# A change to a kernel

A Trainium2 kernel in Tile for eight cores. Each change is traced through the code before it is run; then its result is given, and at the end why.

## The inputs

From the reference program:

~~~python
kernel_name = 'mk_xattn_ffn_d2_seqx_r4_718905'
~~~

The reference program's inputs, by name, type and shape, before any split over the cores:

~~~text
x: bfloat16 [8, 512, 256]
ctx_1024: bfloat16 [8, 64, 256]
L0_ffn_gamma: bfloat16 [256]
L0_ffn_beta: bfloat16 [256]
L0_ffn_w_q: bfloat16 [2048, 256]
L0_ffn_keys: bfloat16 [8, 64, 2, 128]
L0_ffn_key_in: bfloat16 [4096, 256]
L0_ffn_key_out: bfloat16 [4096, 256]
L1_xattn_ln_media_w: bfloat16 [256]
L1_xattn_ln_media_b: bfloat16 [256]
L1_xattn_ln_lat_w: bfloat16 [256]
L1_xattn_ln_lat_b: bfloat16 [256]
L1_xattn_Wq: bfloat16 [256, 512]
L1_xattn_Wk: bfloat16 [256, 512]
L1_xattn_Wv: bfloat16 [256, 512]
L1_xattn_Wout: bfloat16 [512, 256]
L1_ffn_weight: bfloat16 [256, 256]
~~~

## The kernel

This version passes the check below.

~~~python
import ml_dtypes
import numpy as np
import concourse.bass as bass
from concourse import mybir
BF = mybir.dt.bfloat16
F32 = mybir.dt.float32
FR = mybir.dt.float32r
I32 = mybir.dt.int32
AF = mybir.ActivationFunctionType
ALU = mybir.AluOpType
AX = mybir.AxisListType
PSUM = bass.MemoryType.PSUM
RG = [list(range(8))]
LNEXP = "natural_log_exp_and_others"
def input_shard_spec():
    ax = ("core_a", "core_b", "hbm")
    return {"x": (ax, None, None), "ctx_1024": (ax, None, None)}
def bc(ap, dim, n):
    a = ap.unsqueeze(dim)
    shape = list(a.shape)
    shape[dim] = n
    return a.broadcast_to(shape)
def make_consts():
    bf = ml_dtypes.bfloat16
    ident = np.eye(128, dtype=np.float32)
    mask8 = ((np.arange(128)[:, None] // 16) == np.arange(8)[None, :]).astype(np.float32)
    cc = np.arange(32)
    typ, hd = cc // 16, (cc % 16) // 2
    w32 = np.where((typ[:, None] == 0) & (typ[None, :] == 1) & (hd[:, None] == hd[None, :]), -32768.0, 0.0)
    w32q = np.zeros((4, 32, 4, 32), np.float32)
    for q in range(4):
        w32q[q, :, q, :] = w32
    ii = np.zeros((4, 32, 2, 32), np.float32)
    ii[0:2, :, 0] = np.eye(32)
    ii[2:4, :, 1] = np.eye(32)
    sel = np.zeros((2, 8, 8, 128), np.float32)
    for h in range(8):
        sel[:, h, h] = 1.0
    cst = np.concatenate([ident, mask8, ii.reshape(128, 64), w32q.reshape(128, 128)], axis=1).astype(bf)
    iota = np.tile(np.arange(64, dtype=np.int32), (128, 1))
    return cst, sel.reshape(16, 1024).astype(bf), iota
def kernel(tc, ins, outs):
    nc = tc.nc
    cst, sel, iota = make_consts()
    c_const = nc.inline_tensor(cst, name="c_const")
    c_sel = nc.inline_tensor(sel, name="c_sel")
    c_iota = nc.inline_tensor(iota, name="c_iota")
    with (
        tc.tile_pool(name="c", bufs=1) as cp,
        tc.tile_pool(name="ps", bufs=1, space=PSUM) as pp,
        tc.manual_schedule(),
    ):
        body(tc, ins, outs[0], cp, pp, c_const, c_sel, c_iota)
def body(tc, ins, out, cp, pp, c_const, c_sel, c_iota):
    nc = tc.nc
    V, A, G, T = nc.vector, nc.scalar, nc.gpsimd, nc.tensor
    dma = nc.sync.dma_start
    def ps2(name):
        return pp.tile([128, 1024], F32, tag="b2", bufs=3, name=name)
    def ps1(name, dt=F32):
        return pp.tile([128, 512 if dt is F32 else 1024], dt, tag="s", bufs=2, name=name)
    def open_pool(name, **kw):
        p = tc.tile_pool(name=name, bufs=1, **kw)
        return p, p.__enter__()
    def close(p):
        p.__exit__(None, None, None)
    xb = cp.tile([128, 4, 256], BF, name="xb")
    cst = cp.tile([128, 328], BF, name="cst")
    sel_t = cp.tile([128, 8, 128], BF, name="sel_t")
    iota = cp.tile([128, 64], I32, name="iota")
    ctx2 = cp.tile([128, 256], BF, name="ctx2")
    vrow = cp.tile([12, 128], BF, name="vrow")
    x1 = cp.tile([128, 4, 256], F32, name="x1")
    idf = cp.tile([128, 128], FR, name="idf")
    vec = cp.tile([128, 12], F32, name="vec")
    wout = cp.tile([128, 4, 256], BF, name="wout")
    wfr = [cp.tile([128, 2, 512], FR, name=f"wfr{i}") for i in range(3)]
    ternT = cp.tile([128, 2, 256], BF, name="ternT")
    sc = cp.tile([128, 4], F32, name="sc")
    ones = cp.tile([128, 128], F32, name="ones")
    cn2 = cp.tile([128, 2, 128], FR, name="cn2")
    kTc = cp.tile([128, 4, 128], FR, name="kTc")
    vv = cp.tile([128, 5, 8, 65], BF, name="vv")
    epst = cp.tile([128, 1], F32, name="epst")
    warm = cp.tile([128, 512], BF, name="warm")
    mhalf = cp.tile([128, 4], F32, name="mhalf")
    idb = cst[:, 0:128]
    m8 = cst[:, 128:136]
    ii_bias = cst[:, 136:168]
    ii_thr = cst[:, 168:200]
    w32q = cst[:, 200:328].rearrange("p (q c) -> p q c", q=4)
    ffn, fp = open_pool("ffn")
    kout = fp.tile([128, 64, 256], BF, name="kout", offset=0)
    p0 = fp.tile([128, 8, 512], FR, name="p0", offset=0)
    z0 = fp.tile([128, 4, 256], FR, name="z0", offset=16384)
    zT = fp.tile([128, 2, 512], FR, name="zT", offset=20480)
    bd = fp.tile([128, 2, 8, 64], FR, name="bd", offset=24576)
    bdv = fp.tile([128, 8, 2, 16], FR, name="bdv", offset=28672)
    Gt = fp.tile([128, 256, 64], BF, name="Gt", offset=32768)
    kin = fp.tile([128, 32, 256], BF, name="kin", offset=32768)
    wq = fp.tile([128, 16, 256], BF, name="wq", offset=49152)
    keys = fp.tile([128, 4, 256], BF, name="keys", offset=57344)
    keysT = fp.tile([128, 2, 8, 64], BF, name="keysT", offset=59392)
    u = fp.tile([128, 4, 256], BF, name="u", offset=61440)
    mid1, m1 = open_pool("mid1")
    kinT = m1.tile([128, 2, 32, 2, 64], BF, name="kinT", offset=0)
    E = m1.tile([128, 128, 64], BF, name="E", offset=0)
    Mtok = m1.tile([128, 2, 1024], BF, name="Mtok", offset=16384)
    Mb = m1.tile([128, 2, 64, 32], BF, name="Mb", offset=20480)
    uT = m1.tile([128, 2, 512], BF, name="uT", offset=28672)
    xnT = m1.tile([128, 2, 512], BF, name="xnT", offset=30720)
    early, ep = open_pool("early")
    wst = [ep.tile([128, 2, 512], BF, name=f"wst{i}") for i in range(3)]
    w3 = ep.tile([128, 2, 256], BF, name="w3")
    tp = ep.tile([128, 512], BF, name="tp")
    tn = ep.tile([128, 512], BF, name="tn")
    cn = ep.tile([64, 256], FR, name="cn")
    A.dma_start(out=cst[:], in_=c_const[:, :])
    dma(out=xb[:], in_=ins["x"][0].rearrange("(p q) d -> p q d", q=4))
    dma(out=ctx2[0:64, :], in_=ins["ctx_1024"][0])
    dma(out=ctx2[64:128, :], in_=ins["ctx_1024"][0])
    A.dma_start(out=keys[:], in_=ins["L0_ffn_keys"].rearrange("(a h) k p e -> (h k) a (p e)", h=2))
    dma(out=w3[:], in_=ins["L1_ffn_weight"].rearrange("(a p) n -> p a n", p=128))
    dma(out=wq[:], in_=ins["L0_ffn_w_q"].rearrange("(a p) d -> p a d", p=128))
    kiv = ins["L0_ffn_key_in"].rearrange("(x yp y) d -> yp x y d", yp=2, y=32)
    for yq in range(2):
        for yp in range(2):
            dma(out=kin[64 * yp : 64 * yp + 64, 16 * yq : 16 * yq + 16], in_=kiv[yp][:, 16 * yq : 16 * yq + 16])
    for i, nm in enumerate(["L0_ffn_gamma", "L0_ffn_beta", "L1_xattn_ln_media_w", "L1_xattn_ln_media_b", "L1_xattn_ln_lat_w", "L1_xattn_ln_lat_b"]):
        G.dma_start(out=vrow[2 * i : 2 * i + 2, :], in_=ins[nm].rearrange("(a p) -> a p", p=128))
    dma(out=iota[:], in_=c_iota[:, :])
    for g in range(2):
        dma(out=sel_t[64 * g : 64 * g + 8], in_=c_sel[8 * g : 8 * g + 8, :].rearrange("a (h f) -> a h f", h=8))
    for i, nm in enumerate(["L1_xattn_Wq", "L1_xattn_Wk", "L1_xattn_Wv"]):
        dma(out=wst[i][:], in_=ins[nm].rearrange("(a p) n -> p a n", p=128))
    dma(out=wout[:], in_=ins["L1_xattn_Wout"].rearrange("(a p) n -> p a n", p=128))
    def rstd_pool(var_ap, n, nm):
        r = cp.tile([128, 4], F32, name=nm)
        G.tensor_scalar(out=r[:, :n], in0=var_ap, scalar1=1e-5, scalar2=None, op0=ALU.add)
        G.tensor_tensor(out=r[:, :n], in0=r[:, :n], in1=mhalf[:, :n], op=ALU.pow)
        return r
    def rstd_act(var_ap, n, nm):
        l = cp.tile([128, 2], F32, name=nm + "l")
        r = cp.tile([128, 2], F32, name=nm + "r")
        A.activation(out=l[:, :n], in_=var_ap, func=AF.Ln, bias=epst[:, 0:1])
        A.activation(out=r[:, :n], in_=l[:, :n], func=AF.Exp, scale=-0.5)
        return r
    def stats(src, q, mv, st):
        V.bn_stats(out=st[:, q, :], in_=src)
        V.bn_aggr(out=mv[:, q, :], in_=st[:, q, :])
    V.memset(warm[:], 1.0)
    pwarm = ps2("pwarm")
    for i in range(15):
        T.matmul(pwarm[:, 0:512], lhsT=warm[:, 0:128], rhs=warm[:], start=True, stop=True)
    V.memset(ones[:], 1.0)
    V.memset(epst[:], 1e-5)
    V.memset(mhalf[:], -0.5)
    V.memset(vv[:, 0:4, :, 64:65], 1.0)
    V.memset(vv[64:128, 4], 0.0)
    V.memset(vv[0:64, 4, :, 64:65], 1.0)
    cmv = cp.tile([128, 2], F32, name="cmv")
    V.memset(cmv[:], 1.0)
    G.memset(bdv[:].bitcast(F32), 0.0)
    V.tensor_copy(idf[:], idb)
    st0 = cp.tile([128, 4, 6], F32, name="st0")
    mv0 = cp.tile([128, 4, 2], F32, name="mv0")
    r0 = []
    for q in range(4):
        stats(xb[:, q, :], q, mv0, st0)
        r0.append(rstd_pool(mv0[:, q, 1:2], 1, f"r0{q}"))
    pc = ps1("pc", BF)
    for dc in range(2):
        T.transpose(pc[:, 64 * dc : 64 * dc + 64], ctx2[0:64, 128 * dc : 128 * dc + 128], idb[0:64, 0:64])
    for dc in range(2):
        V.tensor_tensor(out=bd[:, dc], in0=bc(pc[:, 64 * dc : 64 * dc + 64], 1, 8), in1=bc(m8, 2, 64), op=ALU.mult)
    for q in range(4):
        V.tensor_scalar(out=z0[:, q, :], in0=xb[:, q, :], scalar1=mv0[:, q, 0:1], scalar2=r0[q][:, 0:1], op0=ALU.subtract, op1=ALU.mult)
    for dc in range(2):
        pz = ps1("pz")
        for q in range(4):
            T.matmul(pz[:, 128 * q : 128 * q + 128], lhsT=z0[:, q, 128 * dc : 128 * dc + 128], rhs=idf[:], start=True, stop=True)
        V.tensor_copy(zT[:, dc, :], pz[:])
    for hh in range(4):
        pt = ps2("pS0")
        for i in range(2):
            hp = 2 * hh + i
            dc, hl = hp // 4, hp % 4
            T.matmul(pt[:, 512 * i : 512 * i + 512], lhsT=bd[:, dc, 2 * hl : 2 * hl + 2, :].rearrange("p a k -> p (a k)"), rhs=zT[:, dc, :], start=True, stop=True)
        A.activation(out=p0[:, 2 * hh : 2 * hh + 2, :].rearrange("p a t -> p (a t)"), in_=pt[:], func=AF.Silu)
    cv = ctx2[:].rearrange("p (a h e) -> p a h e", h=2, e=16)
    for h2 in range(2):
        V.tensor_copy(bdv[64 * h2 : 64 * h2 + 64, :, h2, :], cv[64 * h2 : 64 * h2 + 64, :, h2, :])
    pkk = pp.tile([128, 2, 512], BF, tag="s", bufs=2, name="pkk")
    for p in range(2):
        for a in range(4):
            T.transpose(pkk[:, p, 128 * a : 128 * a + 128], keys[:, a, 128 * p : 128 * p + 128], idb)
    V.tensor_copy(keysT[:].rearrange("p a b c -> p (a b c)"), pkk[:].rearrange("p a b -> p (a b)"))
    cst_ = cp.tile([64, 6], F32, name="cst_")
    V.bn_stats(out=cst_[:], in_=ctx2[0:64, :])
    V.bn_aggr(out=cmv[0:64, :], in_=cst_[:])
    rc = rstd_pool(cmv[:, 1:2], 1, "rc")
    V.tensor_scalar(out=cn[:], in0=ctx2[0:64, :], scalar1=cmv[0:64, 0:1], scalar2=rc[0:64, 0:1], op0=ALU.subtract, op1=ALU.mult)
    pv_ = ps1("pv_", BF)
    T.transpose(pv_[:, 0:12], vrow[0:12, :], idb[0:12, 0:12])
    V.tensor_copy(vec[:], pv_[:, 0:12])
    for dc in range(2):
        pm = ps2("pm")
        for p in range(2):
            for h in range(8):
                T.matmul(pm[:, 512 * p + 64 * h : 512 * p + 64 * h + 64], lhsT=wq[:, 8 * p + h, 128 * dc : 128 * dc + 128], rhs=keysT[:, p, h, :], start=True, stop=True)
        V.tensor_copy(Mtok[:, dc, :], pm[:])
    def kin_quarter(i, eng):
        pk = pp.tile([128, 2, 8, 128], BF, tag="b2", bufs=3, name="pk")
        for dc in range(2):
            for y in range(8):
                T.transpose(pk[:, dc, y, :], kin[:, 8 * i + y, 128 * dc : 128 * dc + 128], idb)
        eng(kinT[:, :, 8 * i : 8 * i + 8].rearrange("p d a b c -> p d (a b c)"), pk[:].rearrange("p d a b -> p d (a b)"))
    st1 = cp.tile([128, 4, 6], F32, name="st1")
    mv1 = cp.tile([128, 4, 2], F32, name="mv1")
    r1 = []
    for q in range(4):
        pa = ps1("pa")
        for hp in range(8):
            T.matmul(pa[:, 32 * hp : 32 * hp + 32], lhsT=p0[:, hp, 128 * q : 128 * q + 128], rhs=bdv[:, hp].rearrange("p a e -> p (a e)"), start=True, stop=True)
        V.tensor_tensor(out=x1[:, q, :], in0=pa[:, 0:256], in1=xb[:, q, :], op=ALU.add)
        stats(x1[:, q, :], q, mv1, st1)
        r1.append(rstd_pool(mv1[:, q, 1:2], 1, f"r1{q}"))
        if q < 2:
            kin_quarter(q, A.copy)
    for q in range(4):
        V.tensor_scalar(out=u[:, q, :], in0=x1[:, q, :], scalar1=mv1[:, q, 0:1], scalar2=r1[q][:, 0:1], op0=ALU.subtract, op1=ALU.mult)
    bst = cp.tile([128, 2, 6], F32, name="bst")
    bmv = cp.tile([128, 2, 2], F32, name="bmv")
    pu = ps1("pu", BF)
    for dc in range(2):
        for q in range(4):
            T.transpose(pu[:, 512 * dc + 128 * q : 512 * dc + 128 * q + 128], u[:, q, 128 * dc : 128 * dc + 128], idb)
    for dc in range(2):
        V.bn_stats(out=bst[:, dc, :], in_=pu[:, 512 * dc : 512 * dc + 512])
        V.bn_aggr(out=bmv[:, dc, :], in_=bst[:, dc, :])
        V.scalar_tensor_tensor(out=bmv[:, dc, 1:2], in0=bmv[:, dc, 0:1], scalar=bmv[:, dc, 0:1], in1=bmv[:, dc, 1:2], op0=ALU.mult, op1=ALU.add)
    A.copy(uT[:].rearrange("p a t -> p (a t)"), pu[:])
    ball = cp.tile([128, 8, 4], F32, name="ball")
    with tc.collective(replica_groups=RG, shared_outs=[ball[:]], sems=1) as ch:
        (recv,) = ch.sems
        inc = ch.remote_dma_broadcast_einops(ball[:], bmv[:].rearrange("p a b -> p (a b)"), remote_sem=recv, repeat="R p f -> S p R f")
        ch.wait_inc(recv, inc, acquire=[ball[:]])
    kin_quarter(2, V.tensor_copy)
    kin_quarter(3, V.tensor_copy)
    def gelu_chunk(c):
        pg = ps2("pg")
        for yl in range(4):
            y = 4 * c + yl
            for dc in range(2):
                for z in range(2):
                    T.matmul(pg[64 * z : 64 * z + 64, 256 * yl : 256 * yl + 256], lhsT=kinT[:, dc, y % 32, y // 32, :], rhs=uT[:, dc, 256 * z : 256 * z + 256], start=dc == 0, stop=dc == 1)
        A.activation(out=Gt[:, :, 4 * c : 4 * c + 4].rearrange("p t y -> p y t"), in_=pg[:].rearrange("p (y t) -> p y t", t=256), func=AF.Gelu)
    G.tensor_copy(kout[:, 0, 0:1], ball[:, 0, 0:1])
    kov = ins["L0_ffn_key_out"].rearrange("(x y) d -> x y d", y=64)
    for yq in range(2):
        for z in range(2):
            dma(out=kout[64 * z : 64 * z + 64, 32 * yq : 32 * yq + 32], in_=kov[:, 32 * yq : 32 * yq + 32])
    for c in range(4):
        gelu_chunk(c)
    gm = cp.tile([128, 8], F32, name="gm")
    ab = cp.tile([128, 4], F32, name="ab")
    V.tensor_reduce(out=gm[:, 0:4].rearrange("p (b a) -> p a b", b=2), in_=ball[:].rearrange("p r (a b) -> p a b r", b=2), op=ALU.add, axis=AX.X)
    V.scalar_tensor_tensor(out=gm[:, 4:6], in0=gm[:, 0:2], scalar=1.0 / 64.0, in1=gm[:, 0:2], op0=ALU.mult, op1=ALU.mult)
    V.scalar_tensor_tensor(out=gm[:, 4:6], in0=gm[:, 2:4], scalar=0.125, in1=gm[:, 4:6], op0=ALU.mult, op1=ALU.subtract)
    rb = rstd_pool(gm[:, 4:6], 2, "rb")
    V.tensor_tensor(out=ab[:, 0:2], in0=rb[:, 0:2], in1=vec[:, 0:2], op=ALU.mult)
    V.scalar_tensor_tensor(out=ab[:, 2:4], in0=gm[:, 0:2], scalar=0.125, in1=ab[:, 0:2], op0=ALU.mult, op1=ALU.mult)
    V.tensor_tensor(out=ab[:, 2:4], in0=vec[:, 2:4], in1=ab[:, 2:4], op=ALU.subtract)
    for dc in range(2):
        V.tensor_scalar(out=xnT[:, dc, :], in0=uT[:, dc, :], scalar1=ab[:, dc : dc + 1], scalar2=ab[:, 2 + dc : 3 + dc], op0=ALU.mult, op1=ALU.add)
    def fold_mb(dc, ty):
        mv_ = Mtok[:, dc, :].rearrange("p (a h k) -> p k a h", a=2, h=8)
        G.tensor_copy(Mb[:, dc, :, 16 * ty : 16 * ty + 16].rearrange("p k (h r) -> p k h r", r=2), bc(mv_[:, :, 1 - ty, :], 3, 2))
    def prep_tail():
        sabs = cp.tile([128, 2], F32, name="sabs")
        w3f = w3[:].rearrange("p a b -> p (a b)")
        V.tensor_reduce(out=sabs[:, 0:1], in_=w3f, op=ALU.add, axis=AX.X, apply_absolute_value=True)
        psc = ps1("psc")
        T.matmul(psc[:, 0:1], lhsT=ones[:], rhs=sabs[:, 0:1], start=True, stop=True)
        for dc in range(2):
            T.matmul(psc[:, 64 * dc + 64 : 64 * dc + 128], lhsT=cn[:, 128 * dc : 128 * dc + 128], rhs=idf[0:64, 0:64], start=True, stop=True)
        V.tensor_scalar(out=sc[:, 0:1], in0=psc[:, 0:1], scalar1=1.0 / 65536.0, scalar2=1e-5, op0=ALU.mult, op1=ALU.max)
        for dc in range(2):
            V.tensor_scalar(out=cn2[:, dc, :].rearrange("p (a f) -> p a f", a=2), in0=bc(psc[:, 64 * dc + 64 : 64 * dc + 128], 1, 2), scalar1=vec[:, 4 + dc : 5 + dc], scalar2=vec[:, 6 + dc : 7 + dc], op0=ALU.mult, op1=ALU.add)
        V.tensor_scalar(out=sc[:, 1:2], in0=sc[:, 0:1], scalar1=0.5, scalar2=None, op0=ALU.mult)
        V.tensor_scalar(out=sc[:, 2:3], in0=sc[:, 0:1], scalar1=-0.5, scalar2=None, op0=ALU.mult)
        V.tensor_scalar(out=tp[:], in0=w3f, scalar1=sc[:, 1:2], scalar2=None, op0=ALU.is_gt)
        V.tensor_scalar(out=tn[:], in0=w3f, scalar1=sc[:, 2:3], scalar2=None, op0=ALU.is_lt)
        V.tensor_tensor(out=tp[:], in0=tp[:], in1=tn[:], op=ALU.subtract)
        pw = ps1("pw", BF)
        for a in range(2):
            for dc in range(2):
                T.transpose(pw[:, 256 * dc + 128 * a : 256 * dc + 128 * a + 128], tp[:, 256 * a + 128 * dc : 256 * a + 128 * dc + 128], idb)
        V.tensor_copy(ternT[:].rearrange("p a b -> p (a b)"), pw[:, 0:512])
    def fr_weight(i):
        G.tensor_copy(wfr[i][:], wst[i][:])
    mid, mp = open_pool("mid")
    def wk(name):
        return mp.tile([128, 2048], BF, tag="wk", bufs=3, name=name)
    vt = mp.tile([128, 4, 8, 2, 8], F32, name="vt")
    top = mp.tile([128, 4, 8, 8], F32, name="top")
    idxT = mp.tile([128, 256], BF, name="idxT")
    T4 = mp.tile([128, 4, 128], BF, name="T4")
    H = mp.tile([128, 2, 64, 64, 2], BF, name="H")
    psims, packed, idxs, cands = {}, {}, {}, {}
    def sims(q):
        psims[q] = []
        for p in range(2):
            ps_ = ps1("psim")
            for dc in range(2):
                T.matmul(ps_[:], lhsT=xnT[:, dc, 128 * q : 128 * q + 128], rhs=Mtok[:, dc, 512 * p : 512 * p + 512], start=dc == 0, stop=dc == 1)
            psims[q].append(ps_)
    def pack(q):
        sp = wk("sp")[:].bitcast(I32)
        for p in range(2):
            V.scalar_tensor_tensor(out=sp[:, 512 * p : 512 * p + 512].rearrange("p (a k) -> p a k", k=64), in0=psims[q][p][:].bitcast(I32).rearrange("p (a k) -> p a k", k=64), scalar=-64, in1=bc(iota[:], 1, 8), op0=ALU.bitwise_and, op1=ALU.bitwise_or)
        packed[q] = sp.bitcast(F32)
    def max64(q):
        for h in range(8):
            for p in range(2):
                V.max(out=vt[:, q, h, p, :], in_=packed[q][:, 512 * p + 64 * h : 512 * p + 64 * h + 64])
    def cand(q):
        cd = mp.tile([128, 8, 20], F32, tag="cand", bufs=2, name="cand")
        cands[q] = cd
        v = vt[:, q]
        G.tensor_tensor(out=cd[:, :, 0:8], in0=bc(v[:, :, 0, 0], 2, 8), in1=v[:, :, 1, 0:8], op=ALU.add)
        G.tensor_tensor(out=cd[:, :, 8:12], in0=bc(v[:, :, 0, 1], 2, 4), in1=v[:, :, 1, 0:4], op=ALU.add)
        G.tensor_tensor(out=cd[:, :, 12:18], in0=v[:, :, 0, 2:8], in1=bc(v[:, :, 1, 0], 2, 6), op=ALU.add)
        G.tensor_tensor(out=cd[:, :, 18:20], in0=v[:, :, 0, 2:4], in1=bc(v[:, :, 1, 1], 2, 2), op=ALU.add)
    def index(q):
        ixi = mp.tile([128, 2, 8, 2], I32, tag="ixi", bufs=2, name="ixi")
        idx = mp.tile([128, 2, 32], BF, tag="idx", bufs=4, name="idx")
        idxs[q] = idx
        G.memset(idx[:], -1.0)
        V.tensor_scalar(out=ixi[:], in0=vt[:, q].bitcast(I32)[:, :, :, 0:2].rearrange("p h a r -> p a h r"), scalar1=63, scalar2=None, op0=ALU.bitwise_and)
        for ty in range(2):
            G.tensor_copy(idx[:, ty, 16 * ty : 16 * ty + 16], ixi[:, ty].rearrange("p h r -> p (h r)"))
    def top8(q):
        for h in range(8):
            V.max(out=top[:, q, h, :], in_=cands[q][:, h, :])
    sims(0)
    pack(0)
    sims(1)
    pack(1)
    gelu_chunk(4)
    max64(0)
    cand(0)
    index(0)
    sims(2)
    for c in range(5, 7):
        gelu_chunk(c)
    max64(1)
    fold_mb(0, 0)
    cand(1)
    index(1)
    fold_mb(0, 1)
    pack(2)
    top8(0)
    for c in range(7, 10):
        gelu_chunk(c)
    sims(3)
    max64(2)
    cand(2)
    index(2)
    fold_mb(1, 0)
    pack(3)
    top8(1)
    for c in range(10, 16):
        gelu_chunk(c)
    max64(3)
    cand(3)
    index(3)
    fold_mb(1, 1)
    for i in (1, 2, 0):
        fr_weight(i)
    top8(2)
    A.preload_act_table_set(LNEXP)
    ixv = idxT[:].rearrange("p (a tb ti) -> p a tb ti", a=2, ti=2)
    def onehot(c):
        for w in range(8 * c, 8 * c + 8):
            V.tensor_scalar(out=H[:, :, :, w, :], in0=ixv, scalar1=float(w), scalar2=None, op0=ALU.is_equal)
    pidx = ps1("pidx")
    for q in range(4):
        z, th = q // 2, q % 2
        for ty in range(2):
            for b in range(2):
                T.matmul(pidx[32 * q : 32 * q + 32, 128 * ty + 64 * b : 128 * ty + 64 * b + 64], lhsT=idxs[2 * z + b][:, ty, :], rhs=idb[:, 64 * th : 64 * th + 64], start=True, stop=True, tile_position=(0, 32 * q))
    topf = top[:].rearrange("p q h k -> p (q h) k")
    d8 = mp.tile([128, 32, 8], F32, name="d8")
    e8 = mp.tile([128, 32, 8], F32, name="e8")
    zs = mp.tile([128, 32], F32, name="zs")
    lz = mp.tile([128, 32], F32, name="lz")
    am = mp.tile([128, 32], F32, name="am")
    mz = mp.tile([128, 32], F32, name="mz")
    b32 = mp.tile([128, 4, 2, 32], F32, name="b32")
    t4 = mp.tile([128, 4, 2, 2, 32], BF, name="t4")
    top8(3)
    V.tensor_tensor(out=d8[:], in0=topf, in1=bc(topf[:, :, 0], 2, 8), op=ALU.subtract)
    A.activation(out=e8[:], in_=d8[:], func=AF.Exp)
    V.tensor_copy(idxT[:], pidx[:, 0:256])
    V.tensor_reduce(out=am[:], in_=vt[:].rearrange("p q h a k -> p (q h) (a k)"), op=ALU.max, axis=AX.X, apply_absolute_value=True)
    V.tensor_reduce(out=zs[:], in_=e8[:], op=ALU.add, axis=AX.X)
    A.activation(out=lz[:], in_=zs[:], func=AF.Ln)
    V.scalar_tensor_tensor(out=am[:], in0=am[:], scalar=2.0 ** -14, in1=topf[:, :, 7], op0=ALU.mult, op1=ALU.subtract)
    onehot(0)
    V.tensor_tensor(out=mz[:], in0=lz[:], in1=topf[:, :, 0], op=ALU.add)
    mzq = mz[:].rearrange("p (q h) -> p q h", q=4)
    for ty in range(2):
        V.tensor_tensor(out=b32[:, :, 0, 16 * ty : 16 * ty + 16].rearrange("p q (h r) -> p q h r", r=2), in0=vt[:, :, :, ty, 0:2], in1=bc(mzq, 3, 2), op=ALU.subtract)
    V.tensor_tensor(out=am[:], in0=am[:], in1=mz[:], op=ALU.add)
    amq = am[:].rearrange("p (q h) -> p q h", q=4)
    for ty in range(2):
        V.tensor_copy(b32[:, :, 1, 16 * ty : 16 * ty + 16].rearrange("p q (h r) -> p q h r", r=2), bc(amq, 3, 2))
    V.tensor_copy(t4[:, :, :, 0, :], b32[:])
    V.tensor_tensor(out=t4[:, :, :, 1, :], in0=b32[:], in1=t4[:, :, :, 0, :], op=ALU.subtract)
    pt4 = ps1("pt4", BF)
    for q in range(4):
        T.transpose(pt4[:, 128 * q : 128 * q + 128], t4[:, q].rearrange("p a b c -> p (a b c)"), idb)
    for z in range(2):
        V.tensor_copy(T4[:, 2 * z : 2 * z + 2, :].rearrange("p th (b i) -> p th b i", b=2), pt4[:, 256 * z : 256 * z + 256].rearrange("p (b th i) -> p th b i", b=2, th=2))
    onehot(1)
    ebuf = {}
    def e_front(c):
        pe = ps2("pe")
        pev = pe[:].rearrange("p (w t) -> p w t", t=128)
        for half in range(2):
            w0 = 8 * c + 4 * half
            hs = slice(4 * half, 4 * half + 4)
            for q in range(4):
                T.matmul(pev[32 * q : 32 * q + 32, hs, :], lhsT=ii_bias, rhs=bc(T4[:, q, :], 1, 4), start=True, stop=False, tile_position=(0, 32 * q))
            for wl in range(4):
                for dc in range(2):
                    for q in range(4):
                        z, th = q // 2, q % 2
                        T.matmul(pev[32 * q : 32 * q + 32, 4 * half + wl, :].rearrange("p (b i) -> p b i", b=2), lhsT=Mb[:, dc, w0 + wl, :], rhs=xnT[:, dc, 256 * z : 256 * z + 256].rearrange("p (b t i) -> p t b i", b=2, t=2)[:, th], start=False, stop=False, tile_position=(0, 32 * q))
            for q in range(4):
                T.matmul(pev[32 * q : 32 * q + 32, hs, :].rearrange("p w (tb ti) -> p tb w ti", ti=2), lhsT=w32q[:, q, :], rhs=H[:, 0, :, w0 : w0 + 4, :], start=False, stop=True, tile_position=(0, 32 * q))
        ec = wk("ec")
        A.activation(out=ec[:, 0:1024], in_=pe[:], func=AF.Exp)
        ebuf[c] = (pev, ec)
    def e_back(c):
        pev, ec = ebuf.pop(c)
        for half in range(2):
            for q in range(4):
                T.matmul(pev[32 * q : 32 * q + 32, 4 * half : 4 * half + 4, :], lhsT=ii_thr, rhs=bc(T4[:, q, :], 1, 4), start=False, stop=True, tile_position=(0, 32 * q), skip_group_check=True)
        V.scalar_tensor_tensor(out=E[:, :, 8 * c : 8 * c + 8].rearrange("p t w -> p w t"), in0=pev, scalar=0.0, in1=ec[:, 0:1024].rearrange("p (w t) -> p w t", t=128), op0=ALU.is_ge, op1=ALU.mult)
    e_front(0)
    for c in range(1, 8):
        e_front(c)
        if c < 7:
            onehot(c + 1)
        e_back(c - 1)
    e_back(7)
    Gv = Gt[:].rearrange("p (b th k t) y -> p b k th (t y)", b=2, th=2, k=8)
    sbuf_ = {}
    def s_step(k):
        if k < 16:
            sbuf_[k] = ps2("pq")
        for tt in range(8):
            for kind in range(2):
                for q in range(4):
                    z, th = q // 2, q % 2
                    kk = k - z
                    if kk < 0 or kk > 15:
                        continue
                    t = 8 * kk + tt
                    o = sbuf_[kk][64 * z : 64 * z + 64, 512 * th + 64 * tt : 512 * th + 64 * tt + 64]
                    qs = slice(32 * q, 32 * q + 32)
                    hot = H[qs, kind, t // 2, :, t % 2]
                    if kind == 0:
                        T.matmul(o, lhsT=hot, rhs=E[qs, t, :], start=True, stop=False, tile_position=(32 * q, 64 * z))
                    else:
                        T.matmul(o, lhsT=E[qs, t, :], rhs=hot, start=False, stop=True, tile_position=(32 * q, 64 * z))
    def ctx_kv():
        pk_ = ps1("pkc")
        for j in range(4):
            for dc in range(2):
                T.matmul(pk_[:, 128 * j : 128 * j + 128], lhsT=wfr[1][:, dc, 128 * j : 128 * j + 128], rhs=cn2[:, dc, :], start=dc == 0, stop=dc == 1)
        pv_ = ps1("pvc")
        for dc in range(2):
            T.matmul(pv_[:], lhsT=cn2[:, dc, :], rhs=wfr[2][:, dc, :], start=dc == 0, stop=dc == 1)
        V.tensor_copy(kTc[:].rearrange("p j f -> p (j f)"), pk_[:])
        V.tensor_copy(vv[0:64, 4, :, 0:64], pv_[0:64, :].rearrange("p (h e) -> p h e", h=8))
    def s_evac(k):
        pq = sbuf_.pop(k)
        pv = pq[:].rearrange("p (th f) -> p th f", th=2)
        g = Gv[:, k // 8, k % 8]
        if k % 4 != 3:
            sv = wk("sv")
            A.copy(sv[:, 0:1024], pq[:])
            V.tensor_tensor(out=g, in0=sv[:, 0:1024].rearrange("p (th f) -> p th f", th=2), in1=g, op=ALU.mult)
        else:
            V.tensor_tensor(out=g, in0=pv, in1=g, op=ALU.mult)
    po = {}
    def up(b, ys):
        if ys.start == 0:
            po[b] = [ps1("po0"), ps1("po1")]
        for y in ys:
            for z in range(2):
                T.matmul(po[b][z][:, 0:256], lhsT=Gt[64 * z : 64 * z + 64, 128 * b : 128 * b + 128, y], rhs=kout[64 * z : 64 * z + 64, y, :], start=y == 0, stop=y == 63)
    s_step(0)
    for k in range(1, 17):
        s_step(k)
        s_evac(k - 1)
        if k == 3:
            prep_tail()
        if k == 6:
            ctx_kv()
        if k >= 10:
            up(0, range(64 * (k - 10) // 7, 64 * (k - 9) // 7))
    close(mid)
    close(early)
    close(mid1)
    late, lp = open_pool("late", reuse_waits="tile")
    st2 = cp.tile([128, 4, 6], F32, name="st2")
    mv2 = cp.tile([128, 4, 2], F32, name="mv2")
    TO = [0, 2, 1, 3]
    zl = lp.tile([128, 4, 256], FR, name="zl")
    znT = lp.tile([128, 2, 512], FR, name="znT")
    qh = [lp.tile([128, 4, 512], FR, name=f"qh{e}") for e in range(2)]
    kh = [lp.tile([128, 4, 640], FR, name=f"kh{e}") for e in range(2)]
    HR = [slice(0, 64), slice(64, 128)]
    AR = [slice(64, 128), slice(0, 64)]
    MR = [slice(64, 72), slice(0, 8)]
    for e in range(2):
        G.memset(qh[e][AR[e]].bitcast(F32), 0.0)
        G.memset(kh[e][AR[e]].bitcast(F32), 0.0)
        G.tensor_copy(kh[e][MR[e]], bc(sel_t[MR[e], e:8:2, 0], 2, 640))
    for e in range(2):
        G.tensor_copy(kh[e][HR[e], :, 512:640], kTc[HR[e]])
    mxn = [lp.tile([128, 128], BF, name=f"mxn{i}") for i in range(2)]
    for i in range(2):
        G.memset(mxn[i][:], 0.0)
    def ln2(b):
        for z in range(2):
            q = 2 * z + b
            V.tensor_tensor(out=x1[:, q, :], in0=po[b][z][:, 0:256], in1=x1[:, q, :], op=ALU.add)
        for z in range(2):
            stats(x1[:, 2 * z + b, :], 2 * b + z, mv2, st2)
        r2 = rstd_act(mv2[:, 2 * b : 2 * b + 2, 1], 2, f"r2{b}")
        for z in range(2):
            V.tensor_scalar(out=zl[:, 2 * b + z, :], in0=x1[:, 2 * z + b, :], scalar1=mv2[:, 2 * b + z, 0:1], scalar2=r2[:, z : z + 1], op0=ALU.subtract, op1=ALU.mult)
    def qkv(hf):
        cs = slice(256 * hf, 256 * hf + 256)
        pz = ps2("pzl")
        for dc in range(2):
            for i in range(2):
                T.matmul(pz[:, 512 * dc + 128 * i : 512 * dc + 128 * i + 128], lhsT=zl[:, 2 * hf + i, 128 * dc : 128 * dc + 128], rhs=idf[:], start=True, stop=True)
        for dc in range(2):
            V.tensor_scalar(out=znT[:, dc, cs], in0=pz[:, 512 * dc : 512 * dc + 256], scalar1=vec[:, 8 + dc : 9 + dc], scalar2=vec[:, 10 + dc : 11 + dc], op0=ALU.mult, op1=ALU.add)
        yield
        for j2 in range(2):
            pqk = ps2("pqk")
            for jl in range(2):
                j = 2 * j2 + jl
                for w in range(2):
                    for dc in range(2):
                        T.matmul(pqk[:, 512 * jl + 256 * w : 512 * jl + 256 * w + 256], lhsT=wfr[w][:, dc, 128 * j : 128 * j + 128], rhs=znT[:, dc, cs], start=dc == 0, stop=dc == 1)
            pqv = pqk[:].rearrange("p (j w t) -> p j w t", j=2, w=2)
            for e in range(2):
                A.mul(qh[e][HR[e], 2 * j2 : 2 * j2 + 2, cs], pqv[HR[e], :, 0, :], 0.125)
                V.tensor_copy(kh[e][HR[e], 2 * j2 : 2 * j2 + 2, cs], pqv[HR[e], :, 1, :])
        pvv = ps2("pvv")
        for i in range(2):
            f = 2 * hf + i
            for dc in range(2):
                T.matmul(pvv[:, 512 * i : 512 * i + 512], lhsT=znT[:, dc, 128 * f : 128 * f + 128], rhs=wfr[2][:, dc, :], start=dc == 0, stop=dc == 1)
        A.copy(vv[:, 2 * hf : 2 * hf + 2, :, 0:64], pvv[:].rearrange("p (f h e) -> p f h e", f=2, h=8))
        yield
    m4s, m0s = {}, {}
    def max_early(i, jj, kf):
        if kf == 0 and jj == 0:
            m0s[i] = lp.tile([128, 8, 2, 128], BF, tag="m0", bufs=2, name="m0_")
            m4s[i] = lp.tile([128, 2, 8], F32, tag="m4", bufs=2, name="m4_")
        pr = ps2("pr")
        for hl in range(4):
            h = 4 * jj + hl
            T.matmul(pr[:, 256 * hl : 256 * hl + 256], lhsT=qh[h % 2][:, h // 2, 128 * i : 128 * i + 128], rhs=kh[h % 2][:, h // 2, 256 * kf : 256 * kf + 256], start=True, stop=True)
        ma = lp.tile([128, 4, 256], BF, tag="ma", bufs=2, name="ma_")
        A.copy(ma[:].rearrange("p h f -> p (h f)"), pr[:])
        V.tensor_tensor(out=m0s[i][:, 4 * jj : 4 * jj + 4, kf, :], in0=ma[:, :, 0:128], in1=ma[:, :, 128:256], op=ALU.max)
    def max_ctx(i):
        m4_ = m4s[i]
        pr = ps2("pr")
        for h in range(8):
            T.matmul(pr[:, 64 * h : 64 * h + 64], lhsT=qh[h % 2][:, h // 2, 128 * i : 128 * i + 128], rhs=kh[h % 2][:, h // 2, 512:576], start=True, stop=True)
        V.tensor_reduce(out=m4_[:, 1, :], in_=pr[:, 0:512].rearrange("p (h f) -> p h f", f=64), op=ALU.max, axis=AX.X)
    def max_close(i):
        m4_ = m4s[i]
        V.tensor_tensor(out=m4_[:, 0, :], in0=m4_[:, 0, :], in1=m4_[:, 1, :], op=ALU.max)
        V.tensor_scalar(out=mxn[i % 2][:].rearrange("p (g c) -> p g c", g=2)[:, :, 0:8], in0=bc(m4_[:, 0, :], 1, 2), scalar1=-1.0, scalar2=None, op0=ALU.mult)
    def max_tree(i):
        t = m0s[i]
        V.tensor_tensor(out=t[:, :, 0, :], in0=t[:, :, 0, :], in1=t[:, :, 1, :], op=ALU.max)
        V.tensor_tensor(out=t[:, :, 1, 0:64], in0=t[:, :, 0, 0:64], in1=t[:, :, 0, 64:128], op=ALU.max)
        V.tensor_tensor(out=t[:, :, 0, 0:32], in0=t[:, :, 1, 0:32], in1=t[:, :, 1, 32:64], op=ALU.max)
        V.tensor_reduce(out=m4s[i][:, 0, :], in_=t[:, :, 0, 0:32], op=ALU.max, axis=AX.X)
        max_close(i)
    def max_step(i, j):
        if j == 0:
            m4s[i] = lp.tile([128, 2, 8], F32, tag="m4", bufs=2, name="m4_")
        if j == 4:
            max_ctx(i)
            max_close(i)
            return
        pr = ps2("pr")
        for e in range(2):
            T.matmul(pr[:, 512 * e : 512 * e + 512], lhsT=qh[e][:, j, 128 * i : 128 * i + 128], rhs=kh[e][:, j, 0:512], start=True, stop=True)
        V.tensor_reduce(out=m4s[i][:, 0, 2 * j : 2 * j + 2], in_=pr[:].rearrange("p (e f) -> p e f", e=2), op=ALU.max, axis=AX.X)
    def max_fin(i):
        pmx = ps1("pmx", BF)
        T.transpose(pmx[:, 0:128], mxn[i % 2][:], idb)
        for e in range(2):
            V.tensor_copy(qh[e][MR[e], :, 128 * i : 128 * i + 128], bc(pmx[MR[e], 0:128], 1, 4))
    avb = lp.tile([128, 4, 512], BF, name="avb")
    PTs = {}
    def score(hf, j, g):
        if g == 0:
            PTs[hf, j] = lp.tile([128, 2, 5, 256], BF, tag="PT", bufs=3, name="PT")
        PT = PTs[hf, j]
        cs = slice(256 * hf, 256 * hf + 256)
        pt = ps2("pst")
        nf = 2 if g < 2 else 1
        for e in range(2):
            for fl in range(nf):
                f0 = 256 * g + 128 * fl
                T.matmul(pt[:, 512 * e + 256 * fl : 512 * e + 256 * fl + 256], lhsT=kh[e][:, j, f0 : f0 + 128], rhs=qh[e][:, j, cs], start=True, stop=True)
        A.activation(out=PT[:, :, 2 * g : 2 * g + nf, :], in_=pt[:].rearrange("p (e f t) -> p e f t", e=2, t=256)[:, :, 0:nf, :], func=AF.Exp)
    def av(hf, j):
        PT = PTs.pop((hf, j))
        pav = ps1("pav")
        pv4 = pav[:, 0:260].rearrange("p (e q c) -> p e q c", e=2, q=2)
        for e in range(2):
            for i in range(2):
                for ft in range(5):
                    T.matmul(pv4[:, e, i, :], lhsT=PT[:, e, ft, 128 * i : 128 * i + 128], rhs=vv[:, ft, 2 * j + e, :], start=ft == 0, stop=ft == 4)
        rcp = lp.tile([128, 2, 2], F32, tag="rcp", bufs=2, name="rcp")
        V.reciprocal(rcp[:], pv4[:, :, :, 64])
        V.tensor_tensor(out=avb[:, 2 * hf : 2 * hf + 2, 128 * j : 128 * j + 128].rearrange("p q (e c) -> p e q c", e=2), in0=pv4[:, :, :, 0:64], in1=bc(rcp[:], 3, 64), op=ALU.mult)
    st3 = cp.tile([128, 4, 6], F32, name="st3")
    mv3 = cp.tile([128, 4, 2], F32, name="mv3")
    xo = lp.tile([128, 4, 256], BF, name="xo")
    every = lp.tile([128, 4, 8, 256], BF, name="every")
    ov = out.rearrange("r (p q) d -> p q r d", q=4)
    def finish(i):
        q = TO[i]
        pat = ps1("pat", BF)
        for k in range(4):
            T.transpose(pat[:, 128 * k : 128 * k + 128], avb[:, i, 128 * k : 128 * k + 128], idb)
        avT = lp.tile([128, 512], BF, tag="avT", bufs=2, name="avT")
        (V.tensor_copy if i < 3 else A.copy)(avT[:], pat[:, 0:512])
        yield
        pwo = ps1("pwo")
        for k in range(4):
            T.matmul(pwo[:, 0:256], lhsT=avT[:, 128 * k : 128 * k + 128], rhs=wout[:, k, :], start=k == 0, stop=k == 3)
        V.tensor_tensor(out=x1[:, q, :], in0=pwo[:, 0:256], in1=x1[:, q, :], op=ALU.add)
        stats(x1[:, q, :], q, mv3, st3)
        r3 = rstd_act(mv3[:, q, 1:2], 1, f"r3{q}")
        zf = lp.tile([128, 256], BF, tag="zf", bufs=2, name="zf")
        V.tensor_scalar(out=zf[:], in0=x1[:, q, :], scalar1=mv3[:, q, 0:1], scalar2=r3[:, 0:1], op0=ALU.subtract, op1=ALU.mult)
        yield
        pzf = ps1("pzf", BF)
        for dc in range(2):
            T.transpose(pzf[:, 128 * dc : 128 * dc + 128], zf[:, 128 * dc : 128 * dc + 128], idb)
        zfT = lp.tile([128, 256], BF, tag="zfT", bufs=2, name="zfT")
        V.tensor_copy(zfT[:], pzf[:, 0:256])
        yield
        pf = ps1("pf")
        for dc in range(2):
            T.matmul(pf[:, 0:256], lhsT=zfT[:, 128 * dc : 128 * dc + 128], rhs=ternT[:, dc, :], start=dc == 0, stop=dc == 1)
        V.scalar_tensor_tensor(out=xo[:, q, :], in0=pf[:, 0:256], scalar=sc[:, 0:1], in1=x1[:, q, :], op0=ALU.mult, op1=ALU.add)
        with tc.collective(replica_groups=RG, shared_outs=[every[:, q]], sems=1) as ch:
            (recv,) = ch.sems
            inc = ch.remote_dma_broadcast_einops(every[:, q], xo[:, q, :], remote_sem=recv, repeat="R p f -> S p R f")
            ch.wait_inc(recv, inc, acquire=[every[:, q]])
        dma(out=ov[:, q], in_=every[:, q])
        yield
    ln2(0)
    up(1, range(0, 24))
    g0 = qkv(0)
    next(g0)
    up(1, range(24, 34))
    next(g0)
    up(1, range(34, 44))
    for n, (i, jj) in enumerate([(0, 0), (0, 1), (1, 0), (1, 1)]):
        max_early(i, jj, 0)
        up(1, range(44 + 5 * n, 49 + 5 * n))
    ln2(1)
    max_ctx(0)
    max_ctx(1)
    g1 = qkv(1)
    next(g1)
    next(g1)
    for i in range(2):
        for jj in range(2):
            max_early(i, jj, 1)
        max_tree(i)
    max_fin(0)
    max_fin(1)
    def lane(hf, others):
        for j in range(4):
            for g in range(3):
                score(hf, j, g)
                if others:
                    others.pop(0)()
            if j > 0:
                av(hf, j - 1)
        while others:
            others.pop(0)()
        av(hf, 3)
    o0 = [lambda i=i, j=j: max_step(i, j) for i in (2, 3) for j in range(5)]
    o0.insert(6, lambda: max_fin(2))
    o0.append(lambda: max_fin(3))
    lane(0, o0)
    fa, fb = finish(0), finish(1)
    lane(1, [lambda g=g: next(g) for s in range(4) for g in (fa, fb)])
    fa, fb = finish(2), finish(3)
    for s in range(4):
        next(fa)
        next(fb)
    close(late)
    close(ffn)
~~~

## The check

Each version is built for the chip and then run in the instruction-level simulator with its race detector on. The run must end, and the outputs must be finite and agree with the reference within bounds. A version can fail by a data race, a semaphore race, a deadlock, NaN or inf, wrong values, a read of memory that it has not written, or a refusal by the build. The simulator fills memory that was never written with NaN and refuses most reads of bytes that still belong to an earlier tile. Tile gives a tile its slot at its first write; tiles of one tag take their slots in the order in which the code first writes them, while other ready work may be reordered; a deadlock over slots is found when the kernel is built. The race detector takes semaphore waits and drains, with what follows from them, as order. Queue order serves between TensorE's matmuls and transposes, except in the row-tile case below; on another engine it does not order a compute instruction's write after an earlier compute instruction's read, whatever the distance. It also counts as data races, when nothing orders them, two engines on one PSUM bank and 32-partition quadrant, reads included; two matmuls from different row tiles of one tiling mode into one bank and quadrant; and two Pool instructions in which different Q7 cores both read or both write the same 16 partitions, the cores being counted from each operand's start partition. A wait on an engine's compute instruction covers its earlier compute instructions. Most reads of SBUF or PSUM bytes last written under another tensor's name are refused, padding included.

## Change 1, to the kernel above

~~~diff
--- before.py
+++ after.py
@@ -104,7 +104,7 @@
     u = fp.tile([128, 4, 256], BF, name="u", offset=61440)
     mid1, m1 = open_pool("mid1")
     kinT = m1.tile([128, 2, 32, 2, 64], BF, name="kinT", offset=0)
-    E = m1.tile([128, 128, 64], BF, name="E", offset=0)
+    E = m1.tile([128, 64, 64, 2], BF, name="E", offset=0)
     Mtok = m1.tile([128, 2, 1024], BF, name="Mtok", offset=16384)
     Mb = m1.tile([128, 2, 64, 32], BF, name="Mb", offset=20480)
     uT = m1.tile([128, 2, 512], BF, name="uT", offset=28672)
@@ -149,9 +149,11 @@
         V.bn_stats(out=st[:, q, :], in_=src)
         V.bn_aggr(out=mv[:, q, :], in_=st[:, q, :])
     V.memset(warm[:], 1.0)
-    pwarm = ps2("pwarm")
-    for i in range(15):
-        T.matmul(pwarm[:, 0:512], lhsT=warm[:, 0:128], rhs=warm[:], start=True, stop=True)
+    def keep_warm(n):
+        pwarm = ps2("pwarm")
+        for i in range(n):
+            T.matmul(pwarm[:, 0:512], lhsT=warm[:, 0:128], rhs=warm[:], start=True, stop=True)
+    keep_warm(18)
     V.memset(ones[:], 1.0)
     V.memset(epst[:], 1e-5)
     V.memset(mhalf[:], -0.5)
@@ -180,6 +182,7 @@
         for q in range(4):
             T.matmul(pz[:, 128 * q : 128 * q + 128], lhsT=z0[:, q, 128 * dc : 128 * dc + 128], rhs=idf[:], start=True, stop=True)
         V.tensor_copy(zT[:, dc, :], pz[:])
+        keep_warm(3)
     for hh in range(4):
         pt = ps2("pS0")
         for i in range(2):
@@ -195,11 +198,6 @@
         for a in range(4):
             T.transpose(pkk[:, p, 128 * a : 128 * a + 128], keys[:, a, 128 * p : 128 * p + 128], idb)
     V.tensor_copy(keysT[:].rearrange("p a b c -> p (a b c)"), pkk[:].rearrange("p a b -> p (a b)"))
-    cst_ = cp.tile([64, 6], F32, name="cst_")
-    V.bn_stats(out=cst_[:], in_=ctx2[0:64, :])
-    V.bn_aggr(out=cmv[0:64, :], in_=cst_[:])
-    rc = rstd_pool(cmv[:, 1:2], 1, "rc")
-    V.tensor_scalar(out=cn[:], in0=ctx2[0:64, :], scalar1=cmv[0:64, 0:1], scalar2=rc[0:64, 0:1], op0=ALU.subtract, op1=ALU.mult)
     pv_ = ps1("pv_", BF)
     T.transpose(pv_[:, 0:12], vrow[0:12, :], idb[0:12, 0:12])
     V.tensor_copy(vec[:], pv_[:, 0:12])
@@ -208,7 +206,7 @@
         for p in range(2):
             for h in range(8):
                 T.matmul(pm[:, 512 * p + 64 * h : 512 * p + 64 * h + 64], lhsT=wq[:, 8 * p + h, 128 * dc : 128 * dc + 128], rhs=keysT[:, p, h, :], start=True, stop=True)
-        V.tensor_copy(Mtok[:, dc, :], pm[:])
+        A.copy(Mtok[:, dc, :], pm[:])
     def kin_quarter(i, eng):
         pk = pp.tile([128, 2, 8, 128], BF, tag="b2", bufs=3, name="pk")
         for dc in range(2):
@@ -225,8 +223,8 @@
         V.tensor_tensor(out=x1[:, q, :], in0=pa[:, 0:256], in1=xb[:, q, :], op=ALU.add)
         stats(x1[:, q, :], q, mv1, st1)
         r1.append(rstd_pool(mv1[:, q, 1:2], 1, f"r1{q}"))
-        if q < 2:
-            kin_quarter(q, A.copy)
+        if q in (0, 3):
+            kin_quarter(q // 3, A.copy)
     for q in range(4):
         V.tensor_scalar(out=u[:, q, :], in0=x1[:, q, :], scalar1=mv1[:, q, 0:1], scalar2=r1[q][:, 0:1], op0=ALU.subtract, op1=ALU.mult)
     bst = cp.tile([128, 2, 6], F32, name="bst")
@@ -246,7 +244,6 @@
         inc = ch.remote_dma_broadcast_einops(ball[:], bmv[:].rearrange("p a b -> p (a b)"), remote_sem=recv, repeat="R p f -> S p R f")
         ch.wait_inc(recv, inc, acquire=[ball[:]])
     kin_quarter(2, V.tensor_copy)
-    kin_quarter(3, V.tensor_copy)
     def gelu_chunk(c):
         pg = ps2("pg")
         for yl in range(4):
@@ -280,6 +277,11 @@
         sabs = cp.tile([128, 2], F32, name="sabs")
         w3f = w3[:].rearrange("p a b -> p (a b)")
         V.tensor_reduce(out=sabs[:, 0:1], in_=w3f, op=ALU.add, axis=AX.X, apply_absolute_value=True)
+        cst_ = cp.tile([64, 6], F32, name="cst_")
+        V.bn_stats(out=cst_[:], in_=ctx2[0:64, :])
+        V.bn_aggr(out=cmv[0:64, :], in_=cst_[:])
+        rc = rstd_pool(cmv[:, 1:2], 1, "rc")
+        V.tensor_scalar(out=cn[:], in0=ctx2[0:64, :], scalar1=cmv[0:64, 0:1], scalar2=rc[0:64, 0:1], op0=ALU.subtract, op1=ALU.mult)
         psc = ps1("psc")
         T.matmul(psc[:, 0:1], lhsT=ones[:], rhs=sabs[:, 0:1], start=True, stop=True)
         for dc in range(2):
@@ -301,11 +303,12 @@
         G.tensor_copy(wfr[i][:], wst[i][:])
     mid, mp = open_pool("mid")
     def wk(name):
-        return mp.tile([128, 2048], BF, tag="wk", bufs=3, name=name)
+        return mp.tile([128, 2048], BF, tag="wk", bufs=4, name=name)
     vt = mp.tile([128, 4, 8, 2, 8], F32, name="vt")
     top = mp.tile([128, 4, 8, 8], F32, name="top")
     idxT = mp.tile([128, 256], BF, name="idxT")
     T4 = mp.tile([128, 4, 128], BF, name="T4")
+    thr = mp.tile([128, 128], F32, name="thr")
     H = mp.tile([128, 2, 64, 64, 2], BF, name="H")
     psims, packed, idxs, cands = {}, {}, {}, {}
     def sims(q):
@@ -344,6 +347,7 @@
         for h in range(8):
             V.max(out=top[:, q, h, :], in_=cands[q][:, h, :])
     sims(0)
+    kin_quarter(3, V.tensor_copy)
     pack(0)
     sims(1)
     pack(1)
@@ -443,39 +447,46 @@
         ec = wk("ec")
         A.activation(out=ec[:, 0:1024], in_=pe[:], func=AF.Exp)
         ebuf[c] = (pev, ec)
+    def thresholds():
+        pthr = ps1("pthr")
+        for q in range(4):
+            z, th = q // 2, q % 2
+            for b in range(2):
+                for hl in range(2):
+                    T.matmul(pthr[32 * q : 32 * q + 32, 64 * b : 64 * b + 64], lhsT=t4[:, 2 * z + b, 1, hl, :], rhs=idb[:, 64 * th : 64 * th + 64], start=hl == 0, stop=hl == 1, tile_position=(0, 32 * q))
+        V.tensor_scalar(out=thr[:], in0=pthr[:, 0:128], scalar1=-1.0, scalar2=None, op0=ALU.mult)
     def e_back(c):
         pev, ec = ebuf.pop(c)
-        for half in range(2):
-            for q in range(4):
-                T.matmul(pev[32 * q : 32 * q + 32, 4 * half : 4 * half + 4, :], lhsT=ii_thr, rhs=bc(T4[:, q, :], 1, 4), start=False, stop=True, tile_position=(0, 32 * q), skip_group_check=True)
-        V.scalar_tensor_tensor(out=E[:, :, 8 * c : 8 * c + 8].rearrange("p t w -> p w t"), in0=pev, scalar=0.0, in1=ec[:, 0:1024].rearrange("p (w t) -> p w t", t=128), op0=ALU.is_ge, op1=ALU.mult)
+        ek = wk("ek")
+        V.tensor_tensor(out=ek[:, 0:1024].rearrange("p (w t) -> p w t", t=128), in0=pev, in1=bc(thr[:], 1, 8), op=ALU.is_ge)
+        (G if c < 6 else V).tensor_tensor(out=E[:, :, 8 * c : 8 * c + 8, :].rearrange("p tb w ti -> p w tb ti"), in0=ek[:, 0:1024].rearrange("p (w tb ti) -> p w tb ti", w=8, ti=2), in1=ec[:, 0:1024].rearrange("p (w tb ti) -> p w tb ti", w=8, ti=2), op=ALU.mult)
     e_front(0)
+    thresholds()
     for c in range(1, 8):
         e_front(c)
         if c < 7:
             onehot(c + 1)
         e_back(c - 1)
     e_back(7)
+    for p0_, p1_ in [(0, 16), (16, 64)]:
+        for q in range(4):
+            for ty in range(2):
+                rows = slice(32 * q + 16 * ty, 32 * q + 16 * ty + 16)
+                (dma if ty == 0 else A.dma_start)(out=H[rows, 1 - ty, p0_:p1_], in_=E[rows, p0_:p1_])
     Gv = Gt[:].rearrange("p (b th k t) y -> p b k th (t y)", b=2, th=2, k=8)
     sbuf_ = {}
     def s_step(k):
         if k < 16:
             sbuf_[k] = ps2("pq")
         for tt in range(8):
-            for kind in range(2):
-                for q in range(4):
-                    z, th = q // 2, q % 2
-                    kk = k - z
-                    if kk < 0 or kk > 15:
-                        continue
-                    t = 8 * kk + tt
-                    o = sbuf_[kk][64 * z : 64 * z + 64, 512 * th + 64 * tt : 512 * th + 64 * tt + 64]
-                    qs = slice(32 * q, 32 * q + 32)
-                    hot = H[qs, kind, t // 2, :, t % 2]
-                    if kind == 0:
-                        T.matmul(o, lhsT=hot, rhs=E[qs, t, :], start=True, stop=False, tile_position=(32 * q, 64 * z))
-                    else:
-                        T.matmul(o, lhsT=E[qs, t, :], rhs=hot, start=False, stop=True, tile_position=(32 * q, 64 * z))
+            for q in range(4):
+                z, th = q // 2, q % 2
+                kk = k - z
+                if kk < 0 or kk > 15:
+                    continue
+                t = 8 * kk + tt
+                qs = slice(32 * q, 32 * q + 32)
+                T.matmul(sbuf_[kk][64 * z : 64 * z + 64, 512 * th + 64 * tt : 512 * th + 64 * tt + 64], lhsT=H[qs, 0, t // 2, :, t % 2], rhs=H[qs, 1, t // 2, :, t % 2], start=True, stop=True, tile_position=(32 * q, 64 * z))
     def ctx_kv():
         pk_ = ps1("pkc")
         for j in range(4):
@@ -503,14 +514,13 @@
         for y in ys:
             for z in range(2):
                 T.matmul(po[b][z][:, 0:256], lhsT=Gt[64 * z : 64 * z + 64, 128 * b : 128 * b + 128, y], rhs=kout[64 * z : 64 * z + 64, y, :], start=y == 0, stop=y == 63)
+    prep_tail()
+    ctx_kv()
+    keep_warm(8)
     s_step(0)
     for k in range(1, 17):
         s_step(k)
         s_evac(k - 1)
-        if k == 3:
-            prep_tail()
-        if k == 6:
-            ctx_kv()
         if k >= 10:
             up(0, range(64 * (k - 10) // 7, 64 * (k - 9) // 7))
     close(mid)
@@ -616,7 +626,7 @@
         pmx = ps1("pmx", BF)
         T.transpose(pmx[:, 0:128], mxn[i % 2][:], idb)
         for e in range(2):
-            V.tensor_copy(qh[e][MR[e], :, 128 * i : 128 * i + 128], bc(pmx[MR[e], 0:128], 1, 4))
+            (V.tensor_copy if e == 0 else A.copy)(qh[e][MR[e], :, 128 * i : 128 * i + 128], bc(pmx[MR[e], 0:128], 1, 4))
     avb = lp.tile([128, 4, 512], BF, name="avb")
     PTs = {}
     def score(hf, j, g):
@@ -693,6 +703,7 @@
     ln2(1)
     max_ctx(0)
     max_ctx(1)
+    keep_warm(12)
     g1 = qkv(1)
     next(g1)
     next(g1)
~~~

### Trace

1. The hunks in order.
   - `E` becomes `[128, 64, 64, 2]`, still 16384 bytes at `mid1` offset 0.
   - `pwarm` becomes `keep_warm(n)`, tag `b2` (3 slots, 2 banks each). It is called with 18, 3 (twice), 8 and 12.
   - The `cst_`/`rc`/`cn` block moves into `prep_tail`.
   - `Mtok` is copied by `A`.
   - Kin quarters 0 and 1 now run at q = 0 and q = 3.
   - `kin_quarter(3, ...)` moves from before the gelu chunks to after `sims(0)`.
   - `wk` gets 4 slots, and `thr` (512 bytes) is new.
   - `thresholds()` takes tag `s`. `e_back` takes an `ek` from `wk` and multiplies on `G` or `V`.
   - Eight row blocks, in two pieces each, are copied by DMA from `E` into `H`. `s_step` issues one matmul per token.
   - `prep_tail` and `ctx_kv` move before `s_step(0)`.
   - `max_fin` splits its copies over `V` and `A`.

2. Is the layout of `E` sound? `E[:, :, 8c:8c+8, :]` rearranged to `p w tb ti` is [128, 8, 64, 2]. `ek` and `ec` give 1024 = 8·64·2 in the same order. c = 0..7 covers w 0..63, so every element is written before the DMA reads.

3. Does the merged product equal the two old ones? `idx` is memset to -1 and only `16*ty` onwards is filled, so one-hot type 0 lives on rows 0–15 of a quadrant and type 1 on rows 16–31. For ty = 0 the DMA puts `E` rows 0–15 into `H[..., 1, ...]`. For ty = 1 it puts rows 16–31 into `H[..., 0, ...]`. `H0.T @ H1` is then hot0.T·E over the low rows plus E.T·hot1 over the high ones, the old sum. The `w32q` matmuls read `H[:, 0]` in `e_front(0..7)`, all written before the DMAs, and Tile supplies the wait of the overwrite on those reads.

4. Thresholds: `t4` is [128, q, kind, hi/lo, 32]. `t4[:, 2z+b, 1, hl, :]` against 64 identity columns starting at 64·th gives [32, 64] at column 64b, the same (b, i) order that `T4` had. Each pair opens with `start=hl == 0` and closes before the next opens. The Trainium skill's PSUM page says a first matmul clears bits over the bank and quadrant but not the data, so column block 0 survives block 1's start. The old test, pe + thr ≥ 0, becomes pe ≥ -thr. That agrees up to rounding.

5. Moved `cn`: `cmv` is memset to 1.0 early, `cst_` is written before its aggregate, and `cn` is written before `psc` transposes it. `ctx_kv` follows `prep_tail`, so `cn2` exists. This closes.

6. `max_fin`: `V` reads `pmx` at partitions 64–71 and `A` at 0–7. These share a bank but lie in quadrants 2 and 0, so they do not collide.

7. Space: `mid` grows by 4096 + 512 bytes. `mid` adds up to 60928, `early` to 10240, `mid1` to 32768, `ffn` to 65536, and `c` to about 37 KB. The total is near 206.8 KB against about 212,800 usable. It fits, with roughly 6 KB over.

8. The moved `kin_quarter(3, V.tensor_copy)`. Which kinT columns does it supply, and who needs them? It writes y slots 24..31. `gelu_chunk(c)` reads y = 4c..4c+3, so chunks 0–3 need only 0..15, chunk 4 needs 16..19 and chunk 6 is the first to need 24. The destination side closes.

9. The source side: what are the bytes it reads? It transposes `kin[:, 24..31, ...]`. `kin` is `offset=32768` with 32·256·2 = 16384 bytes, that is 32768..49152. `Gt` is also `offset=32768`, with 256·64·2 = 32768 bytes, that is 32768..65536. Rows 24..31 of `kin` lie at 45056..49152, which are `Gt` tokens 96..127. `gelu_chunk(0)` writes `Gt[:, :, 0:4]`, touching 8 bytes of each 128-byte token row, these included. Before the change all four quarters were read before the first gelu. Now `for c in range(4): gelu_chunk(c)` stands before `sims(0)` and the moved call, so `kin` is still live at `Gt`'s first write.

10. How does Tile treat that? A tile gets its place at its first write, and the earlier tile's release depends on all of its accessors. `Gt`'s first write, the `A.activation` of chunk 0, must therefore wait for the transposes of `kin_quarter(3)`.

11. Could those transposes run ahead? Their output `pk` has tag `b2`, `bufs=3`. First writes of a tag follow code order: pg0, pg1, pg2, pg3, then this `pk`. pg0–pg2 fill the three slots. pg3 needs pg0 released, which needs chunk 0's activation to finish. That activation waits for `kin`'s release, which waits for `pk`, which comes after pg3. The cycle is activation 0 → kin release → pk → pg3 → pg0 → activation 0. Reordering other ready work cannot break it, and `manual_schedule` keeping PE in written order only tightens it.

12. Could the overlap instead be let through? If the write went ahead of the release, `kin_quarter(3)` would read bytes last written under the name `Gt`. That alternative depends on placement ignoring later accessors, against the release rule in step 10.

13. Remaining places, briefly. `wk` first writes run ec0, ec1, ek0, ec2, ek1, ...; when ec2 arrives at most ec0, ec1 and ek0 are live, so four slots suffice. ec3, after ec2 and ek1, needs the slots of `ec0` and `ek0`, which `e_back(0)`'s multiply on `G` frees. `keep_warm` tiles are never read, and they free after their matmuls. No second cycle appears there.

14. Forecast: the attention and retrieval arithmetic holds up, but moving the last kin quarter behind the gelu chunks makes `Gt` take over bytes that `kin` still needs. With three `b2` slots this closes a cycle that the build should report as a deadlock. A read of bytes last written under `Gt` is the less likely form of the same fault.

Verdict before the run: it deadlocks (chance of passing: 4 in 100).

### Result

The version deadlocked.

~~~text
concourse.bass_interp.DeadlockException: Deadlock detected!
Tile Gt_133 (needed by I-496, InstActivation from kernel.py::254) is waiting for a slot of tag 'offset=32768 bytes=32768 bufs=1 align_bytes=32' of pool 'ffn' (bufs=1); live tiles on the bytes of that tag's free slots: kin_134.
Tile pg_533 (needed by I-534, InstMatmult from kernel.py::253) is waiting for a slot of tag 'b2' of pool 'ps' (bufs=3); all of that tag's slots are held by pg_479, pg_497, pg_515.
If the tiles on a line above must be live at the same time, raise bufs= for their tag or give some of them another tag.
If tiles on the same bytes must be live at the same time, give one of them other bytes, for example with offset= or a larger ring window.
Core 0, ins I-514, InstActivation from kernel.py::254 deadlocked waiting for instruction I-496, InstActivation from kernel.py::254 to start in instruction I-514
Core 0, ins I-532, InstActivation from kernel.py::254 deadlocked waiting for instruction I-514, InstActivation from kernel.py::254 to start in instruction I-532
Core 0, ins I-535, InstMatmult from kernel.py::253 deadlocked waiting for instruction I-534, InstMatmult from kernel.py::253 to start in instruction I-535
Core 0, ins I-536, InstMatmult from kernel.py::253 deadlocked waiting for instruction I-535, InstMatmult from kernel.py::253 to start in instruction I-536
Core 0, ins I-539, InstMatmult from kernel.py::253 deadlocked waiting for instruction I-538, InstMatmult from concourse/kernel
~~~

## Trying a fix

Steps 9 to 11 found it: Gt_133 waits at I-496, chunk 0's gelu, for kin_134, and pg_533 waits while pg_479, pg_497 and pg_515 hold `b2`. Only the late `kin_quarter(3, ...)` keeps `kin` live. It goes back before the gelu chunks.

~~~diff
--- before.py
+++ after.py
@@ -245,4 +245,5 @@
         ch.wait_inc(recv, inc, acquire=[ball[:]])
     kin_quarter(2, V.tensor_copy)
+    kin_quarter(3, V.tensor_copy)
     def gelu_chunk(c):
         pg = ps2("pg")
@@ -348,5 +349,4 @@
             V.max(out=top[:, q, h, :], in_=cands[q][:, h, :])
     sims(0)
-    kin_quarter(3, V.tensor_copy)
     pack(0)
     sims(1)
~~~

All sixteen `kin` slots per partition half are read before `Gt` is first written, as in the passing kernel, so the cycle opens. No tile or byte is added. The risk lies in what the deadlock hid: the new `E` layout, `thresholds`, the DMA merge into `H`, four `wk` slots and the tight space. The code shows full writes, waits through `E` and `H`, and no second slot cycle, so a pass is likely. Chance of passing: 85 in 100.

The patched version passed the check.

The pass bears out that the late reads of `kin` closed the cycle; the rest of the change passed with it, though no hunk was tested alone, and the patched version was not run on a chip. The patch cures the fault and gives up only the deferral of quarter 3. Any place before `for c in range(4):` would end the cycle. The forecast's "All sixteen `kin` slots per partition half" is wrong: `kin` has 32 slots on every partition.

## Why change 1 failed

The deciding rule is Tile's slot handling, as the check describes it and the message shows it: a tile takes its place at its first write and waits while an earlier tile on those bytes is live. That wait alone is no deadlock. Here the last reads of `kin` stood behind four `pg` tiles in the order of tag `b2`, and with three slots `pg3` needed `pg0` released, which needed `Gt`'s first write. The original kernel was protected by its order: all four `kin_quarter` calls stood before the first `gelu_chunk`, so the last read of `kin` preceded `Gt`'s first write in the code.

On a chip. The build stops while the instructions are being ordered, so no program exists and nothing reaches a chip.

The trace in hindsight. The forecast of a deadlock was right. Steps 9 to 11 decided it. The recounts agree: quarter 3 starts at 32768 + 24·512 = 45056, `Gt` token 96; `mid` adds up to 60928 and `early` to 10240. Step 12's alternative, a read of bytes written under `Gt`, was a guess about placement; the result settles it, since the write waited. Step 11's remark on `manual_schedule` rested on behaviour not printed, but the cycle does not need it. The patched version keeps the changes checked in steps 2 to 7 and the slots of step 13, and passes.

To carry over. When a reader is moved later, check which tiles share its source's bytes: the tile that takes over those bytes waits at its first write for every such reader, so no such reader may itself need anything, a slot included, that comes only after that write. Placing all the readers before that write in the code is the simple way to be safe.
